# A change to a kernel

A Trainium2 kernel in Tile for eight cores. Each change is traced through the code before it is run; then its result is given, and at the end why.

## The inputs

From the reference program:

~~~python
kernel_name = 'mk_xattn_ffn_d1_seqx_r4_a789c2'
~~~

The reference program's inputs, by name, type and shape, before any split over the cores:

~~~text
x: bfloat16 [4, 512, 256]
ctx_1024: bfloat16 [4, 512, 256]
L0_xattn_Wq: bfloat16 [256, 256]
L0_xattn_bq: bfloat16 [256]
L0_xattn_Wo: bfloat16 [256, 256]
L0_xattn_bo: bfloat16 [256]
L0_ffn_gate_w: bfloat16 [8, 256]
L0_ffn_gate_b: bfloat16 [8]
L0_ffn_w1: bfloat16 [8, 256, 352]
L0_ffn_b1: bfloat16 [8, 352]
L0_ffn_w3: bfloat16 [8, 256, 352]
L0_ffn_b3: bfloat16 [8, 352]
L0_ffn_w2: bfloat16 [8, 352, 256]
L0_ffn_b2: bfloat16 [8, 256]
L0_ffn_sw1: bfloat16 [256, 352]
L0_ffn_sb1: bfloat16 [352]
L0_ffn_sw3: bfloat16 [256, 352]
L0_ffn_sb3: bfloat16 [352]
L0_ffn_sw2: bfloat16 [352, 256]
L0_ffn_sb2: bfloat16 [256]
~~~

## The kernel

This version passes the check below. Parts that the changes do not touch are left out, as marked.

~~~python
import random
from concourse import mybir
import concourse.bass as bass
from concourse.kernels.custom_comms.operand import get_peer_info
from concourse.libnrt import ArmIdentity
from concourse.masks import make_identity
BF = mybir.dt.bfloat16
F32 = mybir.dt.float32
U32 = mybir.dt.uint32
I32 = mybir.dt.int32
AF = mybir.ActivationFunctionType
OP = mybir.AluOpType
AX = mybir.AxisListType
ENG = mybir.EngineType
EPS = 1e-5
class Plan:
    def __init__(self, free, banks):
        self.free, self.banks, self.tasks = dict(free), [list(b) for b in banks], []
    def add(self, eng, dur, emit, deps=(), after=(), get=None, tags=None, put=None, weight=0.0, ready=0.0):
        t = dict(eng=eng, dur=dur, emit=emit, deps=list(deps), after=list(after), get=get, tags=tags, put=put,
                 weight=weight, ready=ready, start=None, n=len(self.tasks))
        self.tasks.append(t)
        return t
    @staticmethod
    def lat(a, b):
        if a["eng"] == b["eng"]:
            return {"PE": 0.0, "ACT": 0.14, "DVE": 0.12, "POOL": 0.1}[a["eng"]]
        return 0.2
    def est(self, t):
        if any(d["start"] is None for d in t["deps"] + t["after"]):
            return None
        at = max([self.free[t["eng"]], t["ready"]] + [d["start"] + d["dur"] + self.lat(d, t) for d in t["deps"]]
                 + [d["start"] + 0.001 for d in t["after"]])
        if t["get"]:
# ... lines 35 to 39 left out
    def run(self, noise=None, jitter=0.0):
        rank = {}
        for t in reversed(self.tasks):
            rank.setdefault(t["n"], t["dur"] + t["weight"])
            for d in t["deps"]:
                rank[d["n"]] = max(rank.get(d["n"], d["dur"] + d["weight"]), rank[t["n"]] + d["dur"] + self.lat(d, t))
# ... lines 46 to 49 left out
        while todo:
# ... lines 51 to 54 left out
            first = min(ests, key=lambda x: x[0])
            eng = first[1]["eng"]
            at, t = max(((a, t) for a, t in ests if t["eng"] == eng and a <= first[0] + 0.1), key=lambda x: rank[x[1]["n"]])
            t["start"] = at
            if eng != "NONE":
                self.free[eng] = at + t["dur"]
            if t["get"]:
                b = min((b for b in self.banks if b[0] in t["tags"] and b[1] is not None), key=lambda b: b[1])
                b[1] = None
                held[t["get"]] = b
                t["tag"] = b[0]
            if t["put"]:
                held.pop(t["put"])[1] = at + t["dur"]
            todo.remove(t)
        return max(t["start"] + t["dur"] + t["weight"] for t in self.tasks)
    def order(self):
        return sorted(self.tasks, key=lambda t: (t["start"], t["n"]))
MID = [("PE", .13), ("DVE", .2), ("PE", .26), ("DVE", .34), ("DVE", .34), ("DVE", .08), ("ACT", .19), ("ACT", .09),
       ("DVE", .33), ("POOL", 1.19), ("POOL", .62), ("PE", .13), ("DVE", .2), ("PE", .13), ("DVE", .2), ("PE", .08), ("DVE", .08)]
ROUTE = [("DVE", .08), ("DVE", .13), ("DVE", .08), ("DVE", .08), ("DVE", .08), ("DVE", .07), ("DVE", .14), ("DVE", .14), ("DVE", .08), ("DVE", .07),
         ("PE", .07), ("DVE", .13)]
STEPS = [MID + [("ACT", .15)] + ROUTE,
         MID + [("DVE", .07), ("ACT", .15), ("DVE", .07), ("DVE", .12), ("DVE", .08), ("DVE", .08)] + ROUTE]
SILUS = ((0, 6), (6, 11), (11, 17), (17, 22), (22, 25))
# ... lines 79 to 87 stand in the diff
            eng, dur = STEPS[j][i]
            dep = [done[i - 1]] if i > begin else []
            if i == 11 and begin <= 8:
                dep = [done[8]]
            if i == 13 and begin <= 10:
                dep = [done[10], done[12]]
            bank = {}
            if eng == "PE":
                bank = dict(get=("mid", j, i), tags=("MB",))
            elif i > begin and STEPS[j][i - 1][0] == "PE" and i != 16:
                bank = dict(put=("mid", j, i - 1))
            elif i == 17 + j:
# ... lines 100 to 106 stand in the diff
    for i, (js, cs, how) in enumerate(units):
        n = len(js) * len(cs)
        key = ("u", i)
        dep = sum((xT[j] for j in js), [])
# ... lines 111 to 127 stand in the diff
    table = plan.add("ACT", 1.29, emit("none"), [c1[7]])
    c1[18]["deps"].append(table)
    hs = {}
    for i, (a, b) in enumerate(SILUS):
        for js in ([(0, 1)] if i in joint else [(0,), (1,)]):
            deps = [prods[j, c] for j in js for c in range(a, b) if (j, c) in prods]
            t = plan.add("ACT", .105 + .104 * (b - a) * len(js), emit("silu", js, a, b), [table] + deps)
            for j in js:
                for c in range(a, b):
                    hs[j, c] = t
    for j, ch in enumerate((c0, c1)):
        last, rw, rwT = None, ch[len(STEPS[j]) - 4], ch[len(STEPS[j]) - 1]
        for n, e in enumerate(ADDED):
            cs = expert_chunks(e)
            t = plan.add("PE", .133 * (len(cs) + (e == 8)), emit("out", j, e), {id(hs[j, c]): hs[j, c] for c in cs}.values(),
                         get=("o", j, e), tags=("OB", "MB", "FB", "LB"))
            if e == 8:
                t["deps"].append(rwT)
            last = plan.add("DVE", .34 if e == 8 else .4, emit("add", j, e, n == 0, n == 8),
                            [t, rw] + ([last] if last else []), put=("o", j, e), weight=0.0 if n < 8 else (7.5, 6.0)[j])
# ... lines 148 to 180 stand in the diff
    return {
        "x": (("core_a", "core_b"), "hbm", None),
        "ctx_1024": (("core_a", "core_b"), None, None),
    }
CORES = [[ArmIdentity(n * 128 + k, n=256) for k in range(128)] for n in range(2)]
def nosync(tc, a, b, why):
    tc.add_manual_dep(
# ... lines 188 to 191 left out
def kernel(tc, ins, outs):
# ... lines 193 to 195 left out
    P = {n: ins["L0_ffn_" + n] for n in ("gate_w", "gate_b", "w1", "b1", "w3", "b3", "w2", "b2", "sw1", "sb1", "sw3", "sb3", "sw2", "sb2")}
    out = outs[0]
    with (
        tc.sbuf_pool(name="cst", bufs=1) as cst,
        tc.sbuf_pool(name="wrk", bufs=2) as wrk,
        tc.psum_pool(name="ps", bufs=1) as ps,
    ):
        def T(shape, dt, name, pool=cst, **k):
            return pool.tile(shape, dt, name=name, **k)
        def SC(dt=F32):
            return scores.tile([128, 1024 if dt == F32 else 2048], dt, name="sc", tag="sc", bufs=2)
        def LB():
            return hidden.tile([128, 512], F32, name="lb", tag="lb", bufs=4)
        def FB(dt=F32):
            return ps.tile([128, 512 if dt == F32 else 1024], dt, name="fb", tag="fb", bufs=2)
        def MB(dt=F32):
            return ps.tile([128, 512 if dt == F32 else 1024], dt, name="mb", tag="mb", bufs=1)
        def OB(dt=F32):
            return ps.tile([128, 512 if dt == F32 else 1024], dt, name="ob", tag="ob", bufs=1)
# ... lines 215 to 219 left out
        rows = T([64, 128], BF, "rows")
# ... lines 221 to 225 left out
        nc.sync.dma_start(out=cx[:], in_=ctx[0].rearrange("(j p) d -> p j d", p=128))
        nc.sync.dma_start(out=wq[:], in_=Wq[:, :].rearrange("(k p) d -> p k d", p=128))
        nc.sync.dma_start(out=rq[:], in_=bq[:].rearrange("(k p) -> k p", p=128))
        nc.scalar.preload_act_table_set("natural_log_exp_and_others")
        ident = T([128, 128], BF, "ident")
        make_identity(nc, ident[:])
        zero = T([128, 512], BF, "zero")
# ... lines 233 to 246 stand in the diff
        nc.vector.memset(b2a[:], 0.0)
        ones = T([128, 128], BF, "ones")
        nc.vector.memset(ones[:], 1.0)
        ones16 = T([16, 128], BF, "ones16")
        nc.gpsimd.memset(ones16[:], 1.0)
        own = T([68, 4], BF, "own")
        nc.gpsimd.memset(own[:], 1.0)
        nc.gpsimd.affine_select(out=own[:], in_=own[:], compare_op=OP.is_ge, fill=0.0, base=0, pattern=[[-17, 4]], channel_multiplier=1)
        nc.gpsimd.affine_select(out=own[:], in_=own[:], compare_op=OP.is_ge, fill=0.0, base=16, pattern=[[17, 4]], channel_multiplier=-1)
        iota8 = T([128, 8], F32, "iota8")
        nc.gpsimd.iota(iota8[:], pattern=[[1, 8]], base=0, channel_multiplier=0, allow_small_or_imprecise_dtypes=True)
        w1 = T([128, 2, 3168], BF, "w1")
        w3 = T([128, 2, 3168], BF, "w3")
        w2 = T([128, NCH, 256], BF, "w2")
        nc.sync.dma_start(out=wo[:], in_=Wo[:, :].rearrange("(k p) d -> p k d", p=128))
        nc.sync.dma_start(out=bob[:], in_=bo[:].partition_broadcast(128))
# ... lines 263 to 274 stand in the diff
                for k in range(2):
                    nc.sync.dma_start(
                        out=w[:, k, e0 * 352:(e0 + 2) * 352].rearrange("p (e h) -> p e h", e=2),
                        in_=P[src][e0:e0 + 2, k * 128:(k + 1) * 128, :].rearrange("e p h -> p e h"),
                    )
        nc.sync.dma_start(out=w2[:, 22:24, :], in_=P["sw2"][0:256, :].rearrange("(c p) d -> p c d", p=128))
        nc.sync.dma_start(out=w2[0:96, 24, :], in_=P["sw2"][256:352, :])
        nc.sync.dma_start(out=b2a[0:8, :], in_=P["b2"][:, :])
        nc.sync.dma_start(out=b2a[8:9, :], in_=P["sb2"][:].unsqueeze(0))
        w2f = P["w2"][:, :, :].rearrange("e h d -> (e h) d")
        for a, b in ((0, 11), (11, 22)):
            nc.sync.dma_start(out=w2[:, a:b, :], in_=w2f[a * 128:b * 128, :].rearrange("(c p) d -> p c d", p=128))
        st = T([128, 2, 6], F32, "st")
        mv = T([128, 2, 2], F32, "mv")
        rstd = T([128, 2], F32, "rstd")
        xn = T([128, 2, 256], BF, "xn")
        xnT = [T([128, 2, 128], BF, f"xnT{j}") for j in range(2)]
        QT = [[T([128, 128], BF, f"QT{j}{c}") for c in range(2)] for j in range(2)]
# ... lines 293 to 299 stand in the diff
        indK = T([128, 8], BF, "indK")
        gm = T([128, 1], F32, "gm")
        gf = T([128, 1], BF, "gf")
        gi = T([128, 1], I32, "gi")
        cB = T([128, 256], F32, "cB")
        xr = T([128, 2, 256], F32, "xr")
# ... lines 306 to 309 left out
        x2Tb = T([128, 2, 2, 128], BF, "x2T")
        x2T = [x2Tb[:, :, j, :] for j in range(2)]
        rw = [T([128, 8], F32, f"rw{j}") for j in range(2)]
        rwT = [T([128, 128], BF, f"rwT{j}") for j in range(2)]
        biasT = T([128, 64], F32, "biasT")
        gwT = T([128, 2, 8], BF, "gwT")
        for j in range(2):
            nc.gpsimd.memset(U[:, 24, j, :], 0.0)
            nc.gpsimd.memset(rwp[j][:], 0.0)
            nc.gpsimd.memset(rwp[j][:, 8:9], 1.0)
# ... lines 320 to 325 stand in the diff
            nc.vector.bn_aggr(mv[:, j, :], st[:, j, :])
        def xrstd(j):
            nc.scalar.activation(rstd[:, j:j + 1], mv[:, j, 1:2], AF.Ln, bias=epst[:])
            nc.scalar.activation(rstd[:, j:j + 1], rstd[:, j:j + 1], AF.Exp, scale=-0.5)
        def xnorm(j):
            nc.vector.tensor_scalar(xn[:, j, :], xs[:, j, :], mv[:, j, 0:1], rstd[:, j:j + 1], OP.subtract, OP.mult)
        def xtrans(j, bank=MB):
            p = bank(BF)
            for k in range(2):
                nc.tensor.transpose(p[:, k * 128:(k + 1) * 128], xn[:, j, k * 128:(k + 1) * 128], ident[:])
            nc.vector.tensor_copy(xnT[j][:].rearrange("p k t -> p (k t)"), p[:, 0:256])
        def qproj(j, c, pool):
# ... lines 338 to 347 stand in the diff
                nc.tensor.matmul(kp[:], wq[:, k, c * 128:(c + 1) * 128], ctT[k][:], start=k == 0, stop=k == 1)
            return kp
        def vproj(t2, eng):
            vp = FB()
            for t in (2 * t2, 2 * t2 + 1):
                for k in range(2):
                    nc.tensor.matmul(vp[:, (t % 2) * 256:(t % 2) * 256 + 256], ctT[k][:, t * 128:(t + 1) * 128], wq[:, k, :], start=k == 0, stop=k == 1)
            (eng.copy if eng is nc.scalar else eng.tensor_copy)(
                vaug[:, 2 * t2:2 * t2 + 2, :, 0:16], vp[:].rearrange("p (t h d) -> p t h d", t=2, d=16))
        def gwt(bank):
            rps = bank(BF)
            for k in range(2):
                nc.tensor.transpose(rps[:, 8 * k:8 + 8 * k], gw[:, k * 128:(k + 1) * 128], ident[0:8, 0:8])
            nc.vector.tensor_copy(gwT[:], rps[:, 0:16].rearrange("p (k e) -> p k e", k=2))
        def biast(bank):
            rps = bank(BF)
            nc.tensor.transpose(rps[:, 0:64], rows[:], ident[0:64, 0:64])
            nc.vector.tensor_copy(biasT[:], rps[:, 0:64])
        def residual(bank):
            cbp = bank()
            for c in range(2):
                nc.tensor.matmul(cbp[:, 0:256], bqb[:, c:c + 1].to_broadcast([128, 128]), wo[:, c, :], start=c == 0, stop=c == 1)
            nc.vector.tensor_tensor(cB[:], cbp[:, 0:256], bob[:], OP.add)
            for j in range(2):
                nc.gpsimd.tensor_tensor(xr[:, j, :], xs[:, j, :], cB[:], OP.add)
        def guard_squares():
            for c in range(2):
                nc.vector.tensor_tensor(sqK[c][:], KT[c][:], KT[c][:], OP.mult)
                for j in range(2):
                    nc.vector.tensor_tensor(sqQ[j][c][:], QT[j][c][:], QT[j][c][:], OP.mult)
        def guard_flag(bank):
            gp = bank()
            for c in range(2):
                for t in range(4):
                    i = c * 4 + t
# ... lines 383 to 421 stand in the diff
            nc.vector.reciprocal(rs[:], ov[:, :, 16])
            nc.vector.tensor_tensor(at[:].rearrange("p (h d) -> p h d", d=16), ov[:, :, 0:16],
                                    rs[:].unsqueeze(2).to_broadcast([128, 16, 16]), OP.mult)
        def finish_attention(j, bank):
            at = att["at", j] = T([128, 256], BF, "at", wrk)
            normalise(at, att["o", j])
            with tc.If(unsafe > 0, preferred_fallthrough_block=False):
                mx = T([128, 16], F32, "mx", wrk)
                mb = T([128, 16], BF, "mb", wrk)
                mT = T([16, 128], BF, "mT", wrk)
# ... lines 432 to 438 stand in the diff
                nc.tensor.transpose(tp[0:16, 0:128], mb[:], ident[:])
                nc.vector.tensor_copy(mT[:], tp[0:16, 0:128])
                nc.vector.tensor_tensor(mm[:], mT[:].unsqueeze(1).to_broadcast([16, 16, 128]),
                                        ident[0:16, 0:16].unsqueeze(2).to_broadcast([16, 16, 128]), OP.mult)
                o = OB()
                for s in range(4):
                    pm = T([128, 4, 512], BF, "pm", wrk, bufs=1)
# ... lines 446 to 455 stand in the diff
                        nc.tensor.matmul(w[0:68, :], vaug[:, t, 4 * s:4 * s + 4, :].rearrange("p h d -> p (h d)"), pm[:, t, :],
                                         start=t == 0, stop=t == 3)
                    nc.vector.tensor_tensor(wm[:], w[0:68, :].rearrange("p (h q) -> p h q", h=4),
                                            own[:].unsqueeze(2).to_broadcast([68, 4, 128]), OP.mult)
                    for h in range(4):
                        nc.tensor.matmul(o[:, 68 * s:68 * s + 68], wm[:, h, :], ident[0:68, 0:68], start=h == 0, stop=h == 3)
                normalise(at, o)
        def mid(j):
            def turn(dst, src):
                tp = MB(BF)
                for k in range(2):
                    nc.tensor.transpose(tp[:, k * 128:(k + 1) * 128], src[:, k * 128:(k + 1) * 128], ident[:])
                yield
                nc.vector.tensor_copy(dst, tp[:, 0:256].rearrange("p (k t) -> p k t", k=2))
            at = att["at", j]
            aT = T([128, 2, 128], BF, "aT", wrk)
            yield from turn(aT[:], at)
            yield "aT"
            op = MB()
            for k in range(2):
                nc.tensor.matmul(op[:, 0:256], aT[:, k, :], wo[:, k, :], start=k == 0, stop=k == 1)
            yield
            nc.vector.tensor_tensor(x2[j][:], op[:, 0:256], xr[:, j, :], OP.add)
            s2 = T([128, 6], F32, "s2", wrk)
            m2 = T([128, 2], F32, "m2", wrk)
            r2 = T([128, 1], F32, "r2", wrk)
# ... lines 482 to 486 left out
            nc.scalar.activation(r2[:], m2[:, 1:2], AF.Ln, bias=epst[:])
            yield
            att["exp"] = nc.scalar.activation(r2[:], r2[:], AF.Exp, scale=-0.5)
            yield "r2"
            x2n = T([128, 256], BF, "x2n", wrk)
            nc.vector.tensor_scalar(x2n[:], x2[j][:], m2[:, 0:1], r2[:], OP.subtract, OP.mult)
            yield
            xf = T([128, 256], F32, "xf", wrk)
            xl = T([128, 256], BF, "xl", wrk)
            xlT = T([128, 2, 128], BF, "xlT", wrk)
            nc.gpsimd.tensor_scalar(xf[:], x2[j][:], m2[:, 0:1], r2[:], OP.subtract, OP.mult)
# ... lines 498 to 500 left out
            yield from turn(x2T[j], x2n)
            yield "x2T"
            yield from turn(xlT[:], xl)
            yield "xlT"
            lg = MB()
            for n, (v, k) in enumerate([(v, k) for v in (x2T[j], xlT) for k in range(2)]):
                nc.tensor.matmul(lg[:, 0:8], v[:, k, :], gwT[:, k, :], start=n == 0, stop=n == 3)
            nm = T([128, 1], F32, "nm", wrk)
            ex = T([128, 8], F32, "ex", wrk)
            se = T([128, 1], F32, "se", wrk)
            sm = T([128, 8], F32, "sm", wrk)
            bi = T([128, 8], F32, "bi", wrk)
            t8 = T([128, 8], F32, "t8", wrk)
            i8 = T([128, 8], U32, "i8", wrk)
            f2 = T([128, 2], F32, "f2", wrk)
            r0 = T([128, 8], F32, "r0", wrk)
            yield
            nc.vector.tensor_reduce(nm[:], lg[:, 0:8], AX.X, OP.max, negate=True)
            yield "logits"
            if j == 0:
                nc.scalar.activation(ex[:], lg[:, 0:8], AF.Exp, bias=nm[:], accum_out=se[:])
                yield "ex"
            else:
                th = T([128, 8], F32, "th", wrk)
                nh = T([128, 1], F32, "nh", wrk)
                nc.vector.tensor_scalar(nh[:], nm[:], 0.5, None, OP.mult)
                yield
                a = nc.scalar.activation(th[:], lg[:, 0:8], AF.Tanh, bias=nh[:], scale=0.5)
                nosync(tc, a, att["exp"], "tanh table after the exps")
                yield "ex"
                nc.vector.tensor_scalar(ex[:], th[:], -1.0, 1.0, OP.mult, OP.add)
# ... lines 532 to 534 left out
                nc.vector.scalar_tensor_tensor(ex[:], th[:], 1.0, ex[:], OP.add, OP.mult)
                yield
                nc.vector.tensor_reduce(se[:], ex[:], AX.X, OP.add)
# ... lines 538 to 540 left out
            nc.vector.tensor_scalar(sm[:], ex[:], se[:], None, OP.mult)
            yield
            nc.vector.tensor_tensor(bi[:], sm[:], gbb[:], OP.add)
# ... lines 544 to 550 left out
            nc.vector.scalar_tensor_tensor(r0[:], iota8[:], f2[:, 0:1], sm[:], OP.is_equal, OP.mult)
            yield
            nc.vector.scalar_tensor_tensor(rw[j][:], iota8[:], f2[:, 1:2], sm[:], OP.is_equal, OP.mult)
            yield
            nc.vector.tensor_tensor(rw[j][:], rw[j][:], r0[:], OP.add)
            yield
            nc.vector.tensor_copy(rwp[j][:, 0:8], rw[j][:])
            yield
            tp = MB(BF)
            nc.tensor.transpose(tp[:, 0:128], rwp[j][:], ident[:])
            yield
            nc.vector.tensor_copy(rwT[j][:], tp[:, 0:128])
            att["rw"] = 1
# ... lines 564 to 583 stand in the diff
                        x = x2Tb[:, k, :, :].rearrange("p j t -> p (j t)") if len(self.js) == 2 else x2T[self.js[0]][:, k, :]
                        nc.tensor.matmul(f[0:m, lo:hi], wt[:, k, c * 128:c * 128 + m], x, start=k == 0 and not pre,
# ... lines 586 to 593 stand in the diff
                        nc.vector.tensor_scalar(self.tb[0:self.m, lo:hi], b, b3c, None, OP.add)
            def bias1(self):
# ... lines 596 to 614 stand in the diff
            a = nc.scalar.activation(H[:, c0:c1, j0:j1, :], U[:, c0:c1, j0:j1, :], AF.Silu)
            nosync(tc, a, att["exp"], "silu table after the exps")
        cuts = {352 * e // 128: (352 * e % 128, i) for i, e in enumerate((1, 2, 3, 5, 6, 7))}
        w2lo = T([128, 6, 256], BF, "w2lo")
        w2hi = T([128, 6, 256], BF, "w2hi")
        def split_w2():
            for c, (r, i) in cuts.items():
                nc.gpsimd.affine_select(out=w2lo[:, i, :], in_=w2[:, c, :], compare_op=OP.is_ge, fill=0.0,
                                        base=r - 1, pattern=[[0, 256]], channel_multiplier=-1)
                nc.gpsimd.affine_select(out=w2hi[:, i, :], in_=w2[:, c, :], compare_op=OP.is_ge, fill=0.0,
                                        base=-r, pattern=[[0, 256]], channel_multiplier=1)
        fin = [T([128, 256], BF, f"fin{j}") for j in range(2)]
        acc = [T([128, 256], F32, f"acc{j}") for j in range(2)]
        class Out:
            def __init__(self, j):
                self.j, self.o = j, {}
            def mm(self, e, bank):
                j, o = self.j, bank()
                self.o[e], lo = o, 352 * e
# ... lines 634 to 639 left out
                cs = expert_chunks(e)
                for n, c in enumerate(cs):
                    w = w2[:, c, :]
                    if c in cuts:
                        w = (w2hi if c * 128 < lo else w2lo)[:, cuts[c][1], :]
                    nc.tensor.matmul(o[:, 0:256], H[:, c, j, :], w, start=n == 0, stop=n == len(cs) - 1)
            def add(self, e, first, last):
                j, o = self.j, self.o.pop(e)[:, 0:256]
                src, dst = x2[j] if first else acc[j], fin[j] if last else acc[j]
                if e == 8:
                    nc.vector.tensor_tensor(dst[:], o, src[:], OP.add)
                else:
                    nc.vector.scalar_tensor_tensor(dst[:], o, rw[j][:, e:e + 1], src[:], OP.mult, OP.add)
# ... lines 653 to 670 left out
        def until(g, mark):
            for m in g:
                if m == mark:
                    return
        ordered = tc.manual_schedule(engines={ENG.PE, ENG.Activation, ENG.DVE, ENG.Pool})
        ordered.__enter__()
        scores_pool = tc.psum_pool(name="scores", bufs=1)
        scores = scores_pool.__enter__()
        junk = SC()
        for i in range(WARM):
            nc.tensor.matmul(junk[:, 0:512], zero[:, 0:128], zero[:], start=True, stop=True)
        xstats(0)
        xaggr(0)
        ctp = [OB(BF), FB(BF)]
        for k in range(2):
            for t in range(4):
                nc.tensor.transpose(ctp[k][:, t * 128:(t + 1) * 128], cx[:, t, k * 128:(k + 1) * 128], ident[:])
        nc.scalar.copy(ctT[0][:], ctp[0][:, 0:512])
# ... lines 689 to 691 left out
        kp0 = kproj(0)
        xnorm(0)
        xtrans(0)
        nc.scalar.copy(KT[0][:], kp0[:])
        bp = OB(BF)
        nc.tensor.transpose(bp[:, 0:2], rq[:], ident[0:2, 0:2])
        xaggr(1)
        xrstd(1)
# ... lines 700 to 784 stand in the diff
        m1 = mid(1)
        scores_pool.__exit__(None, None, None)
        hidden_pool = tc.psum_pool(name="hidden", bufs=1)
        hidden = hidden_pool.__enter__()
        bank = dict(MB=MB, OB=OB, FB=FB, LB=LB)
        gens, outs2 = [m0, m1], [Out(0), Out(1)]
# ... lines 791 to 807 stand in the diff
            issue[kind](t.get("tag"), *args)
        ordered.__exit__(None, None, None)
        hidden_pool.__exit__(None, None, None)
        with tc.collective(replica_groups=GROUPS, shared_outs=[e[:] for e in every], sems=2) as cc:
            send(cc)
        store(0)
        store(1)
~~~

## The check

Each version is built for the chip and then run in the instruction-level simulator with its race detector on. The run must end, and the outputs must be finite and agree with the reference within bounds. A version can fail by a data race, a semaphore race, a deadlock, NaN or inf, wrong values, a read of memory that it has not written, or a refusal by the build. The simulator fills memory that was never written with NaN and refuses most reads of bytes that still belong to an earlier tile. Tile gives a tile its slot at its first write; tiles of one tag take their slots in the order in which the code first writes them, while other ready work may be reordered; a deadlock over slots is found when the kernel is built.

## Change 1, to the kernel above

~~~diff
--- before.py
+++ after.py
@@ -79,9 +79,9 @@
 ADDED = (0, 1, 2, 3, 8, 4, 5, 6, 7)
 def expert_chunks(e):
     return (22, 23, 24) if e == 8 else tuple(range(352 * e // 128, (352 * e + 352 + 127) // 128))
-def graph(units, started, joint, emit):
-    plan = Plan(dict(PE=1.25, ACT=0.35, DVE=1.9, POOL=0.0, NONE=0.0),
-                [("MB", 0.0), ("OB", 1.6), ("FB", 0.0), ("FB", 0.0)] + [("LB", 0.6)] * 4)
+def graph(units, joint, emit):
+    plan = Plan(dict(PE=1.0, ACT=0.35, DVE=1.65, POOL=0.0),
+                [("MB", 0.0), ("OB", 1.3), ("FB", 0.2), ("FB", 0.2)] + [("LB", 0.6)] * 4)
     def chain(j, begin, ready):
         done, last = {}, None
         for i in range(begin, len(STEPS[j])):
@@ -100,7 +100,7 @@
                 bank = dict(put=("mid", j, 15))
             done[i] = last = plan.add(eng, dur, emit("mid", j), dep, [last] if last else [], ready=ready if i == begin else 0.0, **bank)
         return done
-    c1 = chain(1, 0, 1.6)
+    c1 = chain(1, 0, 1.4)
     c0 = chain(0, 15, 1.0)
     xT = [[], [c1[12]]]
     prods = {}
@@ -111,17 +111,19 @@
         act, dve = (.25 * n, .264 * n) if len(js) == 1 else (.35, .4)
         if how == "fold":
             dve = .07 + .135 * n
-        if i < started:
-            t = plan.add("NONE", 0.0, emit("none"), get=key, tags=("FB",))
+        if how == "both":
+            t = plan.add("PE", .267 * n + .135 * n, emit("mb", i), dep, get=key, tags=("LB", "FB"))
+            b = plan.add("ACT", .16 + .095 * n, emit("bias", i), [t])
+            b = plan.add("DVE", .07 + .135 * n, emit("prod", i), [b], put=key)
         else:
             t = plan.add("PE", .133 * n, emit("mb", i), dep, get=key, tags=("LB", "FB"))
             t = plan.add("PE", (.2 if how == "fold" else .133) * n, emit("ma", i), [t])
-        b = plan.add("ACT", act, emit("bias", i), [t])
-        if how == "pool":
-            b = plan.add("ACT", act, emit("bias1", i), [t], [b], put=key)
-            b = plan.add("POOL", .28 * n, emit("pool", i), [b])
-        else:
-            b = plan.add("DVE", dve, emit("prod", i), [b], put=key)
+            b = plan.add("ACT", act, emit("bias", i), [t])
+            if how == "pool":
+                b = plan.add("ACT", act, emit("bias1", i), [t], [b], put=key)
+                b = plan.add("POOL", .28 * n, emit("pool", i), [b])
+            else:
+                b = plan.add("DVE", dve, emit("prod", i), [b], put=key)
         for j in js:
             for c in cs:
                 prods[j, c] = b
@@ -148,33 +150,32 @@
     return plan
 NCH = 25
 WARM = 5
+ORDER = (0, 1, 2, 3)
+EARLY = 8
 UNITS = [
-    ((0,), (2, 3), 'stt'),
-    ((0,), (4, 5), 'fold'),
-    ((0,), (6, 7), 'stt'),
     ((0,), (8, 9), 'stt'),
     ((0,), (10, 11), 'stt'),
     ((0,), (12, 13), 'stt'),
-    ((0,), (14, 15), 'fold'),
-    ((0,), (16, 17), 'stt'),
+    ((0,), (14, 15), 'both'),
+    ((0,), (16, 17), 'pool'),
     ((0,), (18, 19), 'stt'),
-    ((1,), (0, 1), 'pool'),
+    ((0,), (20, 21), 'both'),
+    ((0,), (22, 23), 'fold'),
+    ((1,), (0, 1), 'stt'),
     ((1,), (2, 3), 'stt'),
     ((1,), (4, 5), 'stt'),
     ((1,), (6, 7), 'stt'),
     ((1,), (8, 9), 'stt'),
     ((1,), (10, 11), 'stt'),
     ((1,), (12, 13), 'pool'),
-    ((1,), (14, 15), 'stt'),
+    ((1,), (14, 15), 'fold'),
     ((1,), (16, 17), 'stt'),
-    ((1,), (18, 19), 'stt'),
-    ((0, 1), (20,), 'pool'),
-    ((0, 1), (21,), 'stt'),
-    ((0, 1), (22,), 'stt'),
-    ((0, 1), (23,), 'stt'),
-    ((0, 1), (24,), 'pool'),
+    ((1,), (18, 19), 'fold'),
+    ((1,), (20, 21), 'pool'),
+    ((1,), (22, 23), 'stt'),
+    ((0, 1), (24,), 'stt'),
 ]
-JOINT, SEED, JITTER = (), 339823, 0.5
+JOINT, SEED, JITTER = (), 513116, 0.3
 GROUPS = [list(range(8))]
 QLIM, KSCALE = 160.0, 0.4375
 def input_shard_spec():
@@ -233,14 +234,12 @@
         nc.vector.memset(zero[:], 0.0)
         epst = T([128, 1], F32, "epst")
         nc.vector.memset(epst[:], EPS)
-        mask = T([128, 8, 128], BF, "mask")
-        nc.vector.memset(mask[:], 1.0)
-        for hs in (0, 4):
-            m = mask[:, hs:hs + 4, :]
-            nc.gpsimd.affine_select(out=m, in_=m, compare_op=OP.is_ge, fill=0.0, base=-16 * hs,
-                                    pattern=[[-16, 4], [0, 128]], channel_multiplier=1)
-            nc.gpsimd.affine_select(out=m, in_=m, compare_op=OP.is_ge, fill=0.0, base=16 * hs + 15,
-                                    pattern=[[16, 4], [0, 128]], channel_multiplier=-1)
+        heads = T([128, 8], BF, "heads")
+        odd = T([128, 2], F32, "odd")
+        nc.gpsimd.memset(heads[:], 1.0)
+        nc.gpsimd.affine_select(out=heads[:], in_=heads[:], compare_op=OP.is_ge, fill=0.0, base=0, pattern=[[-16, 8]], channel_multiplier=1)
+        nc.gpsimd.affine_select(out=heads[:], in_=heads[:], compare_op=OP.is_ge, fill=0.0, base=15, pattern=[[16, 8]], channel_multiplier=-1)
+        nc.vector.tensor_reduce(odd[:], heads[:].rearrange("p (g i) -> p i g", i=2), AX.X, OP.add)
         vaug = T([128, 4, 16, 17], BF, "vaug")
         nc.vector.memset(vaug[:, :, :, 16:17], 1.0)
         nc.vector.memset(rows[:], 0.0)
@@ -263,12 +262,12 @@
         nc.sync.dma_start(out=gw[:], in_=P["gate_w"][:, :])
         for w, src in ((w1, "sw1"), (w3, "sw3")):
             nc.sync.dma_start(out=w[:, :, 2816:3168], in_=P[src][:, :].rearrange("(k p) h -> p k h", p=128))
-        nc.sync.dma_start(out=rows[2:24, :], in_=P["b1"][:, :].flatten().rearrange("(c p) -> c p", p=128))
-        nc.sync.dma_start(out=rows[24:26, :], in_=P["sb1"][0:256].rearrange("(c p) -> c p", p=128))
-        nc.sync.dma_start(out=rows[26:27, 0:96], in_=P["sb1"][256:352].rearrange("(c p) -> c p", p=96))
-        nc.sync.dma_start(out=rows[27:49, :], in_=P["b3"][:, :].flatten().rearrange("(c p) -> c p", p=128))
-        nc.sync.dma_start(out=rows[49:51, :], in_=P["sb3"][0:256].rearrange("(c p) -> c p", p=128))
-        nc.sync.dma_start(out=rows[51:52, 0:96], in_=P["sb3"][256:352].rearrange("(c p) -> c p", p=96))
+        nc.sync.dma_start(out=rows[27:49, :], in_=P["b1"][:, :].flatten().rearrange("(c p) -> c p", p=128))
+        nc.sync.dma_start(out=rows[49:51, :], in_=P["sb1"][0:256].rearrange("(c p) -> c p", p=128))
+        nc.sync.dma_start(out=rows[51:52, 0:96], in_=P["sb1"][256:352].rearrange("(c p) -> c p", p=96))
+        nc.sync.dma_start(out=rows[2:24, :], in_=P["b3"][:, :].flatten().rearrange("(c p) -> c p", p=128))
+        nc.sync.dma_start(out=rows[24:26, :], in_=P["sb3"][0:256].rearrange("(c p) -> c p", p=128))
+        nc.sync.dma_start(out=rows[26:27, 0:96], in_=P["sb3"][256:352].rearrange("(c p) -> c p", p=96))
         nc.sync.dma_start(out=gbb[:], in_=P["gate_b"][:].partition_broadcast(128))
         for e0 in (0, 2, 4, 6):
             for w, src in ((w1, "w1"), (w3, "w3")):
@@ -293,7 +292,7 @@
         KT = [T([128, 512], BF, f"KT{c}") for c in range(2)]
         bqb = T([128, 2], BF, "bqb")
         bq32 = T([128, 2], F32, "bq32")
-        Qb = [[[T([128, 4, 128], BF, f"Qb{j}{c}{h}") for h in range(2)] for c in range(2)] for j in range(2)]
+        Qb = [[T([128, 2, 128], BF, f"Qb{j}{c}") for c in range(2)] for j in range(2)]
         ctT = [T([128, 512], BF, f"ctT{k}") for k in range(2)]
         sqK = [T([128, 512], BF, f"sqK{c}") for c in range(2)]
         sqQ = [[T([128, 128], BF, f"sqQ{j}{c}") for c in range(2)] for j in range(2)]
@@ -320,6 +319,7 @@
         every = [T([128, 8, 256], BF, f"every{j}") for j in range(2)]
         for j in range(2):
             nc.gpsimd.memset(every[j][:].rearrange("p r d -> p (r d)").bitcast(F32), 0.0)
+        att = {}
         def xstats(j):
             nc.vector.bn_stats(st[:, j, :], xs[:, j, :])
         def xaggr(j):
@@ -338,10 +338,11 @@
             q = pool()
             for k in range(2):
                 nc.tensor.matmul(q[:, 0:128], wq[:, k, c * 128:(c + 1) * 128], xnT[j][:, k, :], start=k == 0, stop=k == 1)
-            nc.vector.tensor_scalar(QT[j][c][:], q[:, 0:128], bq32[:, c:c + 1], None, OP.add)
-        def qmask(j, c, h, eng):
-            eng.tensor_tensor(Qb[j][c][h][:], QT[j][c][:].unsqueeze(1).to_broadcast([128, 4, 128]),
-                              mask[:, 4 * h:4 * h + 4, :], OP.mult)
+            for i in range(2):
+                nc.vector.tensor_scalar(Qb[j][c][:, i, :], q[:, 0:128], bq32[:, c:c + 1], odd[:, i:i + 1], OP.add, OP.mult)
+            att["q", j, c] = q
+        def qsquare(j, c):
+            nc.vector.tensor_scalar(QT[j][c][:], att.pop(("q", j, c))[:, 0:128], bq32[:, c:c + 1], None, OP.add)
         def kproj(c):
             kp = FB()
             for k in range(2):
@@ -383,39 +384,32 @@
                     nc.tensor.matmul(gp[:, i * 8:(i + 1) * 8], sqK[c][:, t * 128:(t + 1) * 128], indK[:], start=True, stop=True)
                 for j in range(2):
                     i = 8 + c * 2 + j
-                    nc.tensor.matmul(gp[:, i * 8:(i + 1) * 8], sqQ[j][c][:], mask[:, :, 0], start=True, stop=True)
+                    nc.tensor.matmul(gp[:, i * 8:(i + 1) * 8], sqQ[j][c][:], heads[:], start=True, stop=True)
             nc.vector.tensor_reduce(gm[:], gp[:, 0:96], AX.X, OP.max)
             nc.vector.tensor_scalar(gf[:], gm[:], QLIM, None, OP.is_gt)
         def guard_sum(bank):
             gp = bank()
             nc.tensor.matmul(gp[:, 0:1], ones[:], gf[:], start=True, stop=True)
             nc.vector.tensor_copy(gi[:], gp[:, 0:1])
-        att = {}
         def S(k):
-            j, s, p2 = k // 8, (k % 8) // 2, k % 2
-            c, h = s // 2, s % 2
-            sc = SC()
-            for i in range(2):
-                t = 2 * p2 + i
-                nc.tensor.matmul(sc[:, i * 512:(i + 1) * 512], KT[c][:, t * 128:(t + 1) * 128],
-                                 Qb[j][c][h][:].rearrange("p h q -> p (h q)"), start=True, stop=True)
-            att[k] = sc
+            j, c, t = k // 8, k // 4 % 2, k % 4
+            att[k] = sc = SC()
+            for g in ORDER:
+                r = slice(32 * g, 32 * g + 32)
+                nc.tensor.matmul(sc[:, g * 256:(g + 1) * 256], KT[c][r, t * 128:(t + 1) * 128],
+                                 Qb[j][c][r].rearrange("p h q -> p (h q)"), start=True, stop=True)
         def E(k):
-            j, s, p2 = k // 8, (k % 8) // 2, k % 2
-            if p2 == 0:
-                att["pt", j, s] = T([128, 4, 512], BF, "pt", wrk, bufs=3)
-            pt = att["pt", j, s]
-            nc.scalar.activation(pt[:, 2 * p2:2 * p2 + 2, :], att.pop(k)[:].rearrange("p (t n) -> p t n", t=2), AF.Exp, scale=0.25)
+            att["pt", k] = pt = T([128, 8, 128], BF, "pt", wrk, bufs=4)
+            nc.scalar.activation(pt[:].rearrange("p h q -> p (h q)"), att.pop(k)[:], AF.Exp, scale=0.25)
         def PV(k):
-            j, s = k // 8, (k % 8) // 2
-            if s == 0:
+            j, c, t = k // 8, k // 4 % 2, k % 4
+            if k % 8 == 0:
                 att["o", j] = OB()
-            ov = att["o", j][:, 0:272].rearrange("p (h d) -> p h d", d=17)
-            pt = att.pop(("pt", j, s))
-            for h in range(4):
-                for t in range(4):
-                    nc.tensor.matmul(ov[:, 4 * s + h, :], pt[:, t, h * 128:(h + 1) * 128], vaug[:, t, 4 * s + h, :],
-                                     start=t == 0, stop=t == 3)
+                nc.tensor.matmul(att["o", j][:, 0:272], zero[0:32, 0:128], zero[0:32, 0:272], start=True, stop=False)
+            pt = att.pop(("pt", k))
+            for h in range(8):
+                g = 8 * c + h
+                nc.tensor.matmul(att["o", j][:, 17 * g:17 * g + 17], pt[:, h, :], vaug[:, t, g, :], start=False, stop=k % 8 == 7 and h == 7)
         def normalise(at, o):
             ov = o[:, 0:272].rearrange("p (h d) -> p h d", d=17)
             rs = T([128, 16], F32, "rs", wrk)
@@ -432,7 +426,8 @@
                 mm = T([16, 16, 128], BF, "mm", wrk)
                 for h in range(16):
                     s = bank()
-                    nc.tensor.matmul(s[:, 0:512], Qb[j][h // 8][h // 4 % 2][:, h % 4, :], KT[h // 8][:], start=True, stop=True)
+                    r = slice(h % 8 // 2 * 32, h % 8 // 2 * 32 + 32)
+                    nc.tensor.matmul(s[:, 0:512], Qb[j][h // 8][r, h % 2, :], KT[h // 8][r, :], start=True, stop=True)
                     nc.vector.tensor_reduce(mx[:, h:h + 1], s[:, 0:512], AX.X, OP.max)
                 nc.vector.tensor_scalar(mb[:], mx[:], -1.0, None, OP.mult)
                 tp = MB(BF)
@@ -446,10 +441,12 @@
                     wm = T([68, 4, 128], BF, "wm", wrk, bufs=1)
                     for t in range(4):
                         sc = bank()
-                        nc.tensor.matmul(sc[:, 0:512], KT[s // 2][:, t * 128:(t + 1) * 128],
-                                         Qb[j][s // 2][s % 2][:].rearrange("p h q -> p (h q)"), start=True, stop=False)
                         nc.tensor.matmul(sc[:, 0:512], ones16[:], mm[:, 4 * s:4 * s + 4, :].rearrange("p h q -> p (h q)"),
-                                         start=False, stop=True)
+                                         start=True, stop=False)
+                        for i in range(2):
+                            r = slice(s % 2 * 64 + 32 * i, s % 2 * 64 + 32 * i + 32)
+                            nc.tensor.matmul(sc[:, i * 256:(i + 1) * 256], KT[s // 2][r, t * 128:(t + 1) * 128],
+                                             Qb[j][s // 2][r].rearrange("p h q -> p (h q)"), start=False, stop=i == 1)
                         nc.scalar.activation(pm[:, t, :], sc[:, 0:512], AF.Exp, scale=0.25)
                     w = MB()
                     for t in range(4):
@@ -564,20 +561,31 @@
             yield "rw"
         class Unit:
             def __init__(self, js, cs, how):
-                self.js, self.cs, self.fold = js, cs, how == "fold"
+                self.js, self.cs, self.fold, self.both = js, cs, how == "fold", how == "both"
                 self.m = 96 if cs == (24,) else 128
                 self.out = U[:, cs[0], :, :] if len(js) == 2 else U[:, cs[0]:cs[-1] + 1, js[0], :]
                 self.n = len(js) * len(cs)
                 self.parts = [(cs[0], 0, 256)] if len(js) == 2 else [(c, i * 128, i * 128 + 128) for i, c in enumerate(cs)]
             def mb(self, bank):
                 self.f = bank()
-                self.half(self.f[:, 0:256], w3)
+                if not self.both:
+                    self.half(self.f[:, 0:256], w3)
+                    return
+                n, c0, m = len(self.cs), self.cs[0], self.m
+                pick = ident[0:64, 2 + c0:52 + c0].rearrange("k (g x) -> k g x", x=25)[:, :, 0:n].unsqueeze(3).to_broadcast([64, 2, n, 128])
+                nc.tensor.matmul(self.f[:, 0:256 * n], rows[:], pick, start=True, stop=False)
+                for g, wt in ((0, w3), (1, w1)):
+                    for i, c in enumerate(self.cs):
+                        for k in range(2):
+                            lo = (g * n + i) * 128
+                            nc.tensor.matmul(self.f[0:m, lo:lo + 128], wt[:, k, c * 128:c * 128 + m], x2T[self.js[0]][:, k, :], start=False,
+                                             stop=g == 1 and i == n - 1 and k == 1)
             def ma(self):
                 self.half(self.f[:, 256:512], w1, self.fold)
             def half(self, f, wt, pre=False):
                 n, c0, m = len(self.cs), self.cs[0], self.m
                 if pre:
-                    nc.tensor.matmul(f[:, 0:n * 128], rows[:], ident[0:64, 2 + c0:2 + c0 + n].unsqueeze(2).to_broadcast([64, n, 128]),
+                    nc.tensor.matmul(f[:, 0:n * 128], rows[:], ident[0:64, 27 + c0:27 + c0 + n].unsqueeze(2).to_broadcast([64, n, 128]),
                                      start=True, stop=False)
                 for i, (c, lo, hi) in enumerate(self.parts):
                     for k in range(2):
@@ -586,8 +594,12 @@
                                          stop=k == 1 and (not pre or i == n - 1))
             def bias(self, eng="act"):
                 self.tb = T([128, 256], BF, "tb", wrk, bufs=12)
+                if self.both:
+                    w, m = self.n * 128, self.m
+                    (nc.scalar.copy if eng == "act" else nc.vector.tensor_copy)(self.tb[0:m, 0:w], self.f[0:m, 0:w])
+                    return
                 for c, lo, hi in self.parts:
-                    b, b3c = self.f[0:self.m, lo:hi], biasT[0:self.m, 27 + c:28 + c]
+                    b, b3c = self.f[0:self.m, lo:hi], biasT[0:self.m, 2 + c:3 + c]
                     if eng == "act":
                         nc.scalar.activation(self.tb[0:self.m, lo:hi], b, AF.Identity, bias=b3c)
                     else:
@@ -596,19 +608,23 @@
                 self.ta = T([128, 256], BF, "ta", wrk, bufs=4)
                 for c, lo, hi in self.parts:
                     nc.scalar.activation(self.ta[0:self.m, lo:hi], self.f[0:self.m, 256 + lo:256 + hi], AF.Identity,
-                                         bias=biasT[0:self.m, 2 + c:3 + c])
+                                         bias=biasT[0:self.m, 27 + c:28 + c])
             def pool(self):
                 v = lambda t: t[0:self.m, 0:self.n * 128].rearrange("p (c t) -> p c t", t=128)
                 nc.gpsimd.tensor_tensor(self.out[0:self.m], v(self.ta), v(self.tb), OP.mult)
             def prod(self):
                 m = self.m
+                if self.both:
+                    f = self.f[0:m, 0:self.n * 256].rearrange("p (g c t) -> p g c t", g=2, t=128)
+                    nc.vector.tensor_tensor(self.out[0:m], f[:, 1], self.tb[0:m, 0:self.n * 128].rearrange("p (c t) -> p c t", t=128), OP.mult)
+                    return
                 if self.fold:
                     nc.vector.tensor_tensor(self.out[0:m], self.f[0:m, 256:256 + self.n * 128].rearrange("p (c t) -> p c t", t=128),
                                             self.tb[0:m, 0:self.n * 128].rearrange("p (c t) -> p c t", t=128), OP.mult)
                     return
                 for c, lo, hi in self.parts:
                     o = U[0:m, c, :, :].rearrange("p j t -> p (j t)") if len(self.js) == 2 else U[0:m, c, self.js[0], :]
-                    nc.vector.scalar_tensor_tensor(o, self.f[0:m, 256 + lo:256 + hi], biasT[0:m, 2 + c:3 + c],
+                    nc.vector.scalar_tensor_tensor(o, self.f[0:m, 256 + lo:256 + hi], biasT[0:m, 27 + c:28 + c],
                                                    self.tb[0:m, lo:hi], OP.add, OP.mult)
         def silu(js, c0, c1):
             j0, j1 = js[0], js[-1] + 1
@@ -700,85 +716,97 @@
         nc.vector.tensor_copy(bq32[:], bp[:, 0:2])
         nc.vector.tensor_copy(bqb[:], bp[:, 0:2])
         qproj(0, 0, MB)
-        qmask(0, 0, 0, nc.vector)
-        kp1 = kproj(1)
-        nc.scalar.copy(KT[1][:], kp1[:])
-        vproj(0, nc.scalar)
         S(0)
         S(1)
-        xnorm(1)
-        qmask(0, 0, 1, nc.vector)
         E(0)
         E(1)
-        vproj(1, nc.vector)
-        qproj(0, 1, MB)
-        xtrans(1, OB)
-        qmask(0, 1, 0, nc.vector)
+        kp1 = kproj(1)
+        nc.vector.tensor_copy(KT[1][:], kp1[:])
+        xnorm(1)
+        qsquare(0, 0)
+        vproj(0, nc.vector)
+        xtrans(1)
         S(2)
         E(2)
+        qproj(0, 1, MB)
+        vproj(1, nc.vector)
         S(3)
         E(3)
+        PV(0)
+        PV(1)
+        qsquare(0, 1)
         qproj(1, 0, MB)
-        qmask(1, 0, 0, nc.vector)
-        qmask(1, 0, 1, nc.gpsimd)
-        PV(1)
+        qsquare(1, 0)
         S(4)
         E(4)
-        qmask(0, 1, 1, nc.vector)
-        qproj(1, 1, FB)
-        qmask(1, 1, 0, nc.gpsimd)
-        qmask(1, 1, 1, nc.gpsimd)
+        PV(2)
+        qproj(1, 1, MB)
+        qsquare(1, 1)
         S(5)
         E(5)
-        nc.vector.tensor_scalar(indK[:], mask[:, :, 0], KSCALE, None, OP.mult)
+        PV(3)
+        nc.vector.tensor_scalar(indK[:], heads[:], KSCALE, None, OP.mult)
         guard_squares()
-        PV(3)
         residual(FB)
         S(6)
         E(6)
+        PV(4)
         guard_flag(MB)
+        gwt(FB)
         S(7)
         E(7)
+        PV(5)
         guard_sum(FB)
-        PV(5)
-        gwt(FB)
+        biast(MB)
         S(8)
         E(8)
-        biast(MB)
+        PV(6)
         unsafe = nc.values_load(gi[0:1, 0:1], engines=[ENG.PE, ENG.DVE, ENG.Activation], min_val=0, max_val=128)
-        PV(7)
         S(9)
         E(9)
+        PV(7)
         finish_attention(0, FB)
         m0 = mid(0)
-        until(m0, "aT")
         S(10)
         E(10)
+        until(m0, "aT")
         until(m0, "x2")
         S(11)
         E(11)
-        PV(9)
+        PV(8)
         S(12)
         until(m0, "r2")
         E(12)
+        PV(9)
+        PV(10)
         until(m0, "x2n")
         S(13)
         E(13)
+        PV(11)
         until(m0, "x2T")
         S(14)
         E(14)
-        A = [Unit((0,), (0, 1), "stt")] + [Unit(*u) for u in UNITS]
-        A[0].mb(FB)
-        A[0].ma()
-        A[0].bias("dve")
+        first = [Unit((0,), (c, c + 1), "both") for c in range(0, EARLY, 2)]
+        A = [Unit(*u) for u in UNITS]
+        first[0].mb(FB)
+        PV(12)
+        first[0].bias("dve")
+        first[0].prod()
+        first[1].mb(FB)
+        first[1].bias("dve")
+        first[1].prod()
         S(15)
         E(15)
-        A[0].prod()
-        PV(11)
-        A[1].mb(FB)
-        A[1].ma()
         PV(13)
+        first[2].mb(FB)
+        first[2].bias("dve")
+        first[2].prod()
         split_w2()
+        for u in first[3:]:
+            u.mb(FB)
+            u.bias("dve")
+            u.prod()
+        PV(14)
         until(m0, "xlT")
         PV(15)
         finish_attention(1, SC)
@@ -791,17 +819,17 @@
         issue = dict(
             none=lambda tag: None,
             mid=lambda tag, j: next(gens[j], None),
-            mb=lambda tag, i: A[i + 1].mb(bank[tag]),
-            ma=lambda tag, i: A[i + 1].ma(),
-            bias=lambda tag, i: A[i + 1].bias(),
-            bias1=lambda tag, i: A[i + 1].bias1(),
-            pool=lambda tag, i: A[i + 1].pool(),
-            prod=lambda tag, i: A[i + 1].prod(),
+            mb=lambda tag, i: A[i].mb(bank[tag]),
+            ma=lambda tag, i: A[i].ma(),
+            bias=lambda tag, i: A[i].bias(),
+            bias1=lambda tag, i: A[i].bias1(),
+            pool=lambda tag, i: A[i].pool(),
+            prod=lambda tag, i: A[i].prod(),
             silu=lambda tag, js, a, b: silu(js, a, b),
             out=lambda tag, j, e: outs2[j].mm(e, bank[tag]),
             add=lambda tag, j, e, first, last: outs2[j].add(e, first, last),
         )
-        plan = graph(UNITS, 1, JOINT, lambda kind, *args: (kind, args))
+        plan = graph(UNITS, JOINT, lambda kind, *args: (kind, args))
         plan.run(random.Random(SEED), JITTER)
         for t in plan.order():
             kind, args = t["emit"]
~~~

### Trace

1. Inventory, in diff order.
- `graph`: drops `started`; new start times; a "both" branch (PE, ACT, DVE; put on DVE).
- Constants: `ORDER`, `EARLY = 8`, new `UNITS`, seed and jitter.
- `mask` [128,8,128] becomes `heads` [128,8] BF and `odd` [128,2] F32.
- `rows` DMAs: b3 now in rows 2..26, b1 in rows 27..51.
- `Qb` [128,2,128] per (j,c); `att` is created earlier.
- `qproj` writes Qb straight from PSUM; `qsquare` reads the held bank later.
- `guard_flag` and `indK` use `heads`.
- `S`, `E`, `PV`: 32-row matmuls into tag "sc"; "pt" bufs 4; OB accumulated over eight PVs.
- Unsafe path: 32-row slices.
- `Unit`: "both" mode; bias columns swapped.
- Prologue order, `first` units, issue table.

2. Plan. `first` covers chunks 0..7 of j=0. `UNITS` gives 8..23 for j=0, 0..23 for j=1, and 24 jointly, so all 25 chunks per j are written. `hs` skips missing producers by `if (j, c) in prods`; the early products are issued in the text before the plan, and Tile tracks their data. The "both" branch gets on PE and puts on its last reader, `prod`. `A[i]` now matches `mb` index i, since the extra leading unit is gone. Nothing wrong in the numbering.

3. `heads`: p-16h >= 0 and 15+16h-p >= 0, so one where p//16 = h. `odd` sums heads[p, 2g+i] over g, which is 1 when (p//16)%2 = i. The output is F32, and both are written before `qproj`. Partition 37: p//16 = 2, so odd = (1, 0). Correct.

4. `Qb[:, i, :] = (q + bq32) * odd[:, i]`: one PSUM input, two [P,1] scalars, both F32. This is legal for the Vector engine. Rows 32g..32g+31 hold heads 2g and 2g+1, so the rhs `Qb[j][c][r]` of 256 columns gives head 2g+i in columns g*256+i*128. `pt[:, h, :]` with h = 2g+i agrees.

5. Does holding `att["q", j, c]` in MB (bufs 1) block? The order is qproj(0,0), qsquare(0,0), xtrans(1), qproj(0,1), qsquare(0,1), qproj(1,0), qsquare(1,0), qproj(1,1), qsquare(1,1), guard_flag(MB). Each last reader precedes the next first write, so there is no cycle. `guard_squares` follows all four qsquares, so QT is written.

6. "pt", 4 slots. E(4) needs pt0: PV(0) is issued before it. E(5) needs pt1: PV(1). E(8) needs pt4: PV(4). E(12) needs pt8: PV(8). E(15) needs pt11: PV(11) is issued after E(14), before `first[0].mb`. Good. SC, 2 slots: S(k) needs E(k-2), always issued earlier. OB: PV(8) opens the second one after `finish_attention(0, FB)`. No slot deadlock shows.

7. PV. A zero matmul over 272 columns with start=True clears the bank's bits, writes 0 and sets bits on those columns; 128 matmuls with start=False then add 17 columns each. That avoids several `first_mm` matmuls in one bank. Its K=32 tile at rows 0..31 shares rows with the following K=128 matmuls, so these are not disjoint row tiles. vaug: t=0,1 come from vproj(0) and t=2,3 from vproj(1), both before the PVs that need them. Values hold.

8. S. For S(0), `sc` is [128,1024] F32 = 4 KiB per partition, two 2 KiB banks:
- g=0: rows 0..31, columns 0..255, bank 0.
- g=1: rows 32..63, columns 256..511, bank 0.
- g=2: rows 64..95, columns 512..767, bank 1.
- g=3: rows 96..127, columns 768..1023, bank 1.

Start partitions 0/32/64/96 are legal, each output fits one bank, and every `start=True` group is a single matmul, so clearing bits does no harm to values.

But does anything order g=0 against g=1? Each has K=32, in different row groups. The Trainium skill's tensor-engine page states that such tiles run concurrently, with starts about 4 ns apart, while 256 columns stream for over 100 ns. So both tiles write bank 0, all 128 output partitions, at the same time.

9. Is that a fault or just an in-order queue? Completion in program order does not stop overlap of the streams. The Trainium skill's PSUM page states that different row tiles cannot access one bank at the same time, that software must synchronise them, and that two TensorE writes from different row tiles of one tiling mode into one bank × quadrant raise `PSUM_COLLISION` at 4 or more fp32 columns. Here there are 256. Tile gives two TensorE instructions queue order only, which does not cover row tiles; each row tile would need its own PSUM tile, and here four share one. No instruction sits between g=0 and g=1: `for g in ORDER:` with `ORDER = (0, 1, 2, 3)` puts the two bank-0 writers back to back, then the two bank-1 writers. The pattern repeats for S(0) through S(15).

10. Did the earlier S have this? It used all 128 rows of `KT[c]` and masked Q, so every matmul held the whole array. The row tiling, and with it the conflict, is new.

11. Unsafe path. The `ones16` matmul on row tile 0 opens `sc`, then row slices 0/32 or 64/96 write the same bank. For s%2=1, tiles 0, 64 and 96 share that bank: the same class of conflict. This executes only when `unsafe > 0`, and the path comes after S(0) in any case.

12. "both". `pick` = ident[0:64, 2+c0:52+c0] viewed as [64,2,25], cut to n, broadcast to [64,2,2,128] = 512 columns, exactly one bank. Column 2+c selects b3, 27+c selects b1; w3 is g=0 and w1 is g=1. For c0=20 the slice ends at 72, under 128. The K=64 bias matmul shares rows with the K=128 ones after it. `prod` takes one PSUM input and one SBUF input. `biasT` columns 2+c (b3) and 27+c (b1) match the swapped DMAs, and the fold pick uses 27+c for b1. Consistent.

13. Weighing. Arithmetic, slots, shapes and chunk coverage hold. The remaining fault is in S: two row tiles writing one PSUM bank back to back with nothing ordering them. It is reached at S(0), on every schedule, since PE order is fixed. Expected is a report of a PSUM bank conflict; the doubt is whether the detector treats same-queue row tiles as concurrent. If it does not, the version should pass.

Verdict before the run: it fails with a data race (chance of passing: 27 in 100).

### Result

The version failed with a data race.

~~~text
concourse.bass_interp.WorkerRaceCondition: Worker process crashed during simulation: 1 (exit code 1), 2 (exit code 1), 3 (exit code 1), 4 (exit code 1), 5 (exit code 1), 6 (exit code 1), 7 (exit code 1), 8 (exit code 1)
Worker 1 raised bass_rust.PsumBankConflict: PSUM bank conflict (core 0): PE WRITE(sc_294) and the earlier PE WRITE(sc_294) both use PSUM bank 6, partitions 0-31, and nothing orders them: the earlier instruction is PE instruction #42 and engine PE is only synchronized with PE instructions through #40. PSUM collision: two Tensor Engine matmuls from different row tiles (stationary operands at SBUF partitions 0 and 32, tiling mode 32x128) write the same PSUM bank quadrant (partitions 0-127 and 0-127) without ordering. The PE array runs different row tiles of one tiling mode concurrently; on trn2 t [cut]
Prior Instruction I-295 :  PE Matmult wait:S[DVE_88]>=18 out=[dt.float32@sc_294_set:[[1024, 128], [1, 256]]] in=[dt.bfloat16@Qb00_198_set:[[256, 32], [1, 256]], dt.bfloat16@KT0_194_set:[[512, 32], [1, 128]]] start_tensor_calc=True stop_tensor_calc=True tile_size=(32, 128) tile_position=(0, 0) ldweights=False  layer=timed_kernel
Current Instruction I-296 :  PE Matmult out=[dt.float32@sc_294_set+256:[[1024, 128], [1, 256]]] in=[dt.bfloat16@Qb00_198_set+8192:[[256, 32], [1, 256]], dt.bfloat16@KT0_194_set+16384:[[512, 32], [1, 128]]] start_tensor_calc=True stop_tensor_calc=True tile_size=(32, 128) tile_position=(32, 0) ldweights=False  layer=timed_kernel
Prior Instruction Traceback:
File "kernel.py", line 719, in kernel
S(0)
File "kernel.py", line 399, in S
nc.tensor.matmul(sc[:, g * 256:(g + 1) * 256], KT[c][r, t * 128:(t + 1) * 128],
~~~

## Trying a fix

Steps 8 and 9 found it: I-295 and I-296 are `S(0)`'s g=0 and g=1, tile positions (0, 0) and (32, 0), both in bank 6 of `sc_294`; PE was synchronised only through #40, the earlier is #42. Step 11's fallback conflict is mended too. The message is cut.

~~~diff
--- before.py
+++ after.py
@@ -393,9 +393,11 @@
             nc.vector.tensor_copy(gi[:], gp[:, 0:1])
         def S(k):
-            j, c, t = k // 8, k // 4 % 2, k % 4
+            j, c, hf, tp = k // 8, k // 4 % 2, k // 2 % 2, k % 2
             att[k] = sc = SC()
-            for g in ORDER:
+            for n in ORDER:
+                i, u = n % 2, n // 2
+                g, t, lo = 2 * hf + i, 2 * tp + u, i * 512 + u * 256
                 r = slice(32 * g, 32 * g + 32)
-                nc.tensor.matmul(sc[:, g * 256:(g + 1) * 256], KT[c][r, t * 128:(t + 1) * 128],
+                nc.tensor.matmul(sc[:, lo:lo + 256], KT[c][r, t * 128:(t + 1) * 128],
                                  Qb[j][c][r].rearrange("p h q -> p (h q)"), start=True, stop=True)
         def E(k):
@@ -403,5 +405,5 @@
             nc.scalar.activation(pt[:].rearrange("p h q -> p (h q)"), att.pop(k)[:], AF.Exp, scale=0.25)
         def PV(k):
-            j, c, t = k // 8, k // 4 % 2, k % 4
+            j, c, hf, tp = k // 8, k // 4 % 2, k // 2 % 2, k % 2
             if k % 8 == 0:
                 att["o", j] = OB()
@@ -409,5 +411,5 @@
             pt = att.pop(("pt", k))
             for h in range(8):
-                g = 8 * c + h
+                g, t = 8 * c + 4 * hf + 2 * (h // 4) + h % 2, 2 * tp + h // 2 % 2
                 nc.tensor.matmul(att["o", j][:, 17 * g:17 * g + 17], pt[:, h, :], vaug[:, t, g, :], start=False, stop=k % 8 == 7 and h == 7)
         def normalise(at, o):
@@ -440,12 +442,15 @@
                     pm = T([128, 4, 512], BF, "pm", wrk, bufs=1)
                     wm = T([68, 4, 128], BF, "wm", wrk, bufs=1)
+                    qm = T([128, 4, 128], BF, "qm", wrk, bufs=1)
+                    for i in range(2):
+                        h0 = s % 2 * 4 + 2 * i
+                        nc.vector.tensor_tensor(qm[:, 2 * i:2 * i + 2, :], Qb[j][s // 2][:],
+                                                heads[:, h0:h0 + 2].unsqueeze(2).to_broadcast([128, 2, 128]), OP.mult)
                     for t in range(4):
                         sc = bank()
                         nc.tensor.matmul(sc[:, 0:512], ones16[:], mm[:, 4 * s:4 * s + 4, :].rearrange("p h q -> p (h q)"),
                                          start=True, stop=False)
-                        for i in range(2):
-                            r = slice(s % 2 * 64 + 32 * i, s % 2 * 64 + 32 * i + 32)
-                            nc.tensor.matmul(sc[:, i * 256:(i + 1) * 256], KT[s // 2][r, t * 128:(t + 1) * 128],
-                                             Qb[j][s // 2][r].rearrange("p h q -> p (h q)"), start=False, stop=i == 1)
+                        nc.tensor.matmul(sc[:, 0:512], KT[s // 2][:, t * 128:(t + 1) * 128],
+                                         qm[:].rearrange("p h q -> p (h q)"), start=False, stop=True)
                         nc.scalar.activation(pm[:, t, :], sc[:, 0:512], AF.Exp, scale=0.25)
                     w = MB()
~~~

Each `sc` bank now has one row tile and two token blocks, so the back-to-back writers of different row tiles use different banks. `PV` follows the same index; both `vproj` calls precede `PV(0)`, and slot order is unchanged. The fallback uses a masked, full-height operand and 1 KiB more per partition, beside a smaller "pt". The main risks are that space, an index slip, or a fault behind `S(0)`, such as the zero matmul that opens OB. Chance of passing: 77 in 100.

The patched version passed the check.

The run confirms that one row tile per bank within an `S` call ends the report, and that the new order of heads and tokens in `PV` gives right values; it was not run on a chip. The patch cures the fault. It gives up the all-heads layout of `sc` (two row tiles a call, not four) and, in the fallback's exponent loop, the 32-row score matmuls; the `ones16` matmul and the 32-row matmuls that find the maximum stay. No run tested that hunk alone, and nothing printed shows that the check's inputs make `unsafe > 0`, so the pass may not have executed it.

## Why change 1 failed

The deciding rule, in both the message and the Trainium skill's PSUM page, is that different row tiles of one tiling mode run concurrently and may not write one bank and quadrant unordered; queue order is not enough.

The replaced code used all 128 rows of `KT[c]` with masked `Qb`, so separate row tiles never arose in `S`.

A chip would be harmed: that page measures error 1004 at four or more columns per matmul.

The trace in hindsight. The deciding steps were 8 and 9, and their finding holds. One clause of step 9 is too strict: here row tiles that nothing orders need separate banks, not separate PSUM tiles. In the patched version two row tiles share each `sc` tile, one in each of its two banks, and it passed. Step 10 correctly named what had protected the old `S`.

Step 2 holds: 0 to 7 from `first`, 8 to 23 and 24 recount to 25 chunks for j = 0, and 0 to 23 and 24 recount to 25 for j = 1. Step 12's 512 columns and 72 recount too.

Step 6 misplaces `PV(11)`: the code issues it after `E(13)` and before `S(14)`, so what it says of `E(15)` still stands. Step 7's 128 accumulating matmuls are the total for both j; each zeroed bank receives 64, eight from each of eight `PV` calls. The patched version keeps the K = 32 `zero` matmul and the accumulation, and passed with both. Step 11's second conflict was not reported by a run, since the first stopped at `S(0)`; by the printed code the patched version lacks it.

The result settles step 13's doubt: the detector does treat same-queue row tiles as concurrent. The failing version reached the simulator, so the build found no slot deadlock, as steps 5 and 6 said.

To carry over. When a change slices matmul operands into pieces that occupy different row tiles, such as 32-row pieces, list for each piece its row tile and its PSUM bank, and check that no two different row tiles of one tiling mode write one bank and quadrant without an ordering between them.
